# A change to a kernel

A Trainium2 kernel in raw Bass. Each change is traced through the code before it is run; then its result is given, and at the end why.

## The inputs

The reference program's inputs, by name, type and shape:

~~~text
L0_attn_x: float32 [16, 512, 128]
L0_attn_ln1_g: float32 [128]
L0_attn_ln1_b: float32 [128]
L0_attn_WQ: float32 [128, 128]
L0_attn_bQ: float32 [128]
L0_attn_WK: float32 [128, 128]
L0_attn_bK: float32 [128]
L0_attn_WV: float32 [128, 128]
L0_attn_bV: float32 [128]
L0_attn_WO: float32 [128, 128]
L0_attn_bO: float32 [128]
L0_attn_Wg: float32 [128, 128]
L0_attn_bg: float32 [128]
L0_attn_A: float32 [64]
L0_attn_Bw: float32 [128, 64]
L0_attn_Cw: float32 [64, 128]
L0_attn_ln2_g: float32 [128]
L0_attn_ln2_b: float32 [128]
L0_attn_W1: float32 [128, 512]
L0_attn_b1: float32 [512]
L0_attn_W2: float32 [512, 128]
L0_attn_b2: float32 [128]
L0_ffn_norm_weight: float32 [128]
L0_ffn_gate_weight: bfloat16 [8, 128]
L0_ffn_gate_bias: bfloat16 [8]
L0_ffn_mlp1_weight: bfloat16 [8, 256, 128]
L0_ffn_mlp1_bias: bfloat16 [8, 256]
L0_ffn_mlp2_weight: bfloat16 [8, 128, 128]
L0_ffn_mlp2_bias: bfloat16 [8, 128]
~~~

## The kernel

This version passes the check below. Parts that the changes do not touch are left out, as marked.

~~~python
from contextlib import ExitStack
import numpy as np
import concourse.bass as bass
from concourse import mybir
ALU = mybir.AluOpType
ACT = mybir.ActivationFunctionType
AX = mybir.AxisListType
F32 = mybir.dt.float32
BF16 = mybir.dt.bfloat16
B, T, D = 16, 512, 128
P = 128
NT = T // P
H, DH = 16, 8
NPAIR = H // 2
HG = 4
NG = H // HG
NCH = NG * NT
N = 64
DFF = 512
NJ = DFF // P
E, I = 8, 128
VW = 32
NPART = 3
SHIFT = 6 * DH
EPS = 1e-5
LIMIT, ALPHA = 7.0, 1.702
G_LIMIT = float(LIMIT / (1.0 + np.exp(-ALPHA * LIMIT)))
SCALE = float(1.0 / np.sqrt(np.float32(DH)))
NEG = -1e30
TIE = -1e-37
CONSTS = 4
class Signal:
    def __init__(self, sem, per):
        self.sem, self.per = sem, per
def build(nc, a, out):
    with ExitStack() as ctx:
        def sb(name, shape, dt=F32):
            return ctx.enter_context(nc.sbuf_tensor(name, shape, dt))
        def signal(name, per):
            return Signal(ctx.enter_context(nc.semaphore(name)), per)
        ps = ctx.enter_context(nc.psum_tensor("ps", [P, 8, 512], F32))
        def bank(k):
            return ps[:, k, :]
        def bank_t(k):
            return ps[:, k, :].rearrange("p (t d) -> p t d", t=NT)
        def bank_bf2(k):
            return ps[:, k, :].bitcast(BF16)[:, T:]
        def bank_bf(k):
            return ps[:, k, :].bitcast(BF16)[:, 0:T]
        ident = sb("ident", [P, P])
        identb = sb("identb", [P, P], BF16)
# ... lines 52 to 54 left out
        half = sb("half", [P, NT])
        zrow = sb("zrow", [NPART, T], BF16)
        wq, wk, wv, wo, wg = (sb(n, [P, P]) for n in ("wq", "wk", "wv", "wo", "wg"))
        bw = sb("bw", [P, P])
        cw = sb("cw", [P, P])
        ncw = sb("ncw", [P, P])
        w1 = sb("w1", [P, DFF])
        w2 = sb("w2", [P, NJ, P])
        cols = {n: sb(n, [P, 1]) for n in ("ln1_g", "ln1_b", "bQ", "bK", "ln2_g", "ln2_b")}
        b1c = sb("b1c", [P, NJ])
        acol = sb("acol", [P, 1])
        rows = {n: sb("row_" + n, [P, P]) for n in ("bV", "bg", "b2", "nw")}
        gbias_b = sb("gbias_b", [P, E], BF16)
        gbias = sb("gbias", [P, E])
        gw = sb("gw", [P, E], BF16)
        m1 = sb("m1", [P, E, 2, P], BF16)
        m2 = sb("m2", [P, E, P])
        mb_b = sb("mb_b", [P, E, 2], BF16)
        mbias = sb("mbias", [P, E, 2])
        b2st = sb("b2st", [P, P], BF16)
        xl = sb("xl", [P, 2, NT, D])
        stats = sb("stats", [P, NT, 6])
# ... lines 77 to 86 left out
        nfn = sb("nfn", [P, T], BF16)
        qp = sb("qp", [P, NPART, T], BF16)
        kp = sb("kp", [P, NPART, T], BF16)
        qr = sb("qr", [P, T])
        kr = sb("kr", [P, T])
# ... lines 92 to 98 left out
        mr = sb("mr", [P, NT, H])
        nm = sb("nm", [P, NT, NPART, H], BF16)
        nmT = sb("nmT", [NPART * H, T], BF16)
        NPT = 4
        pt = sb("pt", [P, NPT, HG, 2 * P])
# ... lines 104 to 126 left out
        s1 = sb("s1", [P, NT, D])
        x1 = sb("x1", [P, NT, D])
        x1b = sb("x1b", [P, NT, D])
        st2 = sb("st2", [P, NT, 6])
        mv2 = sb("mv2", [P, NT, 2])
        v2t = sb("v2t", [P, NT])
        r3 = sb("r3", [P, NT])
        h2 = sb("h2", [P, NT, D])
        h2T = sb("h2T", [P, T])
        hid = sb("hid", [P, NJ, T])
        sres = sb("sres", [P, NT, D])
        ga = sb("ga", [P, 2, T])
        warm = sb("warm", [P, NT])
        lin = sb("lin", [P, 2, T])
        gc = sb("gc", [P, 2, T])
        act_t = sb("act_t", [P, 3, T])
        cb = sb("cb", [P, NT, D], BF16)
        z = sb("z", [P, NT, D], BF16)
        zth = sb("zth", [P, NT, D])
        ob = sb("ob", [P, NT, D])
        blank_set = signal("blank_set", 1)
        va_set = signal("va_set", 1)
        stacks_set = signal("stacks_set", 1)
        ident_set = signal("ident_set", 1)
        masks_set = signal("masks_set", 1)
        weights_in = signal("weights_in", 1)
        experts_in = signal("experts_in", 1)
        pad_in = signal("pad_in", 1)
        expert_ps = signal("expert_ps", 1)
        expert_sb = signal("expert_sb", 1)
        consts = signal("consts", 1)
        x_in = signal("x_in", 16)
        xr_in = signal("xr_in", 16)
        xn_copied = signal("xn_copied", 16)
        xc_copied = signal("xc_copied", 16)
        stacks_in = signal("stacks_in", 16 * 6)
        qk_out = signal("qk_out", 16 * 6)
        nm_out = signal("nm_out", 16)
        shift_in = signal("shift_in", 16 * 2)
        out_st = signal("out_st", 16)
        stats_ok = signal("stats_ok", 2)
        mv_ok = signal("mv_ok", 1)
        r1_step = signal("r1_step", 2)
        r2_step = signal("r2_step", 4)
        xn_ok = signal("xn_ok", 2)
        xc_ok = signal("xc_ok", 1)
        sq_ok = signal("sq_ok", 2)
        rs_step = signal("rs_step", 2)
        h0_ok = signal("h0_ok", NT)
# ... lines 176 to 209 left out
        s1_ok = signal("s1_ok", 1)
        x1_ok = signal("x1_ok", 1)
        x1b_ok = signal("x1b_ok", 1)
        st2_ok = signal("st2_ok", 1)
        mv2_ok = signal("mv2_ok", 1)
        r3_step = signal("r3_step", 2)
        h2_ok = signal("h2_ok", 1)
        h2T_ps = signal("h2T_ps", 1)
        h2T_ok = signal("h2T_ok", 1)
        w1_ps = signal("w1_ps", NJ)
        hid_ok = signal("hid_ok", NJ)
        w2_ps = signal("w2_ps", 1)
        s_ok = signal("s_ok", 1)
        nfT_ps = signal("nfT_ps", 1)
        nfn_ok = signal("nfn_ok", 1)
# ... lines 225 to 241 left out
        y_ok = signal("y_ok", 1)
        w_ok = signal("w_ok", 1)
        ob_ok = signal("ob_ok", 1)
        spare = {}
        def apart(eng, b):
            if not isinstance(b, int):
                eng.sem_inc(spare[eng], 1)
        def set_spare(eng, name):
            spare[eng] = ctx.enter_context(nc.semaphore(name))
        def done(signal, batch, count=None):
            value = batch * signal.per + (signal.per if count is None else count)
            if isinstance(value, int) and value <= 0:
                return blank_set.sem, 1
            return signal.sem, value
        x_d = a["x"].rearrange("b (t p) d -> b p t d", p=P)
        o_d = out.rearrange("b (t p) d -> b p t d", p=P)
        def row_of(v):
            return v.rearrange("(o d) -> o d", o=1).broadcast_to([P, v.shape[0]])
        def col_of(v, n=1):
            return v.rearrange("(j p) -> p j", j=n)
        WEIGHTS = [
            (wq[:], a["WQ"]), (wk[:], a["WK"]), (wv[:], a["WV"]), (wo[:], a["WO"]), (wg[:], a["Wg"]),
            (w1[:], a["W1"]), (w2[:], a["W2"].rearrange("(j p) d -> p j d", j=NJ)),
            *((cols[n][:], col_of(a[n])) for n in cols),
            (b1c[:], col_of(a["b1"], NJ)), (acol[0:N, :], col_of(a["A"])),
            (rows["bV"][:], row_of(a["bV"])), (rows["bg"][:], row_of(a["bg"])),
            (rows["b2"][:], row_of(a["b2"])), (rows["nw"][:], row_of(a["norm_weight"])),
            (gbias_b[:], row_of(a["gate_bias"])), (gw[:], a["gate_weight"].rearrange("e h -> h e")),
            (mb_b[:], a["mlp1_bias"].rearrange("e (i s) -> i e s", s=2)),
        ]
        EXPERTS = [
            (m1raw[:], a["mlp1_weight"].rearrange("e (i s) h -> i e s h", s=2)),
            (m2raw[:], a["mlp2_weight"].rearrange("e h i -> h e i")),
        ]
        PADDED = [
            (bw[:, 0:N], a["Bw"]), (cw[0:N, :], a["Cw"]),
            (ncw[N:N + 1, :], a["bO"].rearrange("(o d) -> o d", o=1)),
            *((b2st[E * c:E * (c + 1), :], a["mlp2_bias"]) for c in range(NPART)),
        ]
        BLANKS = [
            (half[:], -0.5), (ident[:], 0.0), (identb[:], 0.0), (bw[:], 0.0), (cw[:], 0.0), (ncw[:], 0.0), (b2st[:], 0.0),
            (mask[:], 0.0), (tie[:], 0.0), (sel[:], 0.0),
        ]
        two_ones = float(np.array([0x3F803F80], np.uint32).view(np.float32)[0])
        LATER_BLANKS = [
            (kd[0][:].rearrange("p n t -> p (n t)").bitcast(F32), two_ones), (zrow[:], 0.0), (cp[:], 0.0),
            (qz[0][:], 0.0), (st[:], 0.0),
        ]
        ONES = [(st[N:N + 1], 1.0), *((va[:, i, :, :, DH:DH + 1], 1.0) for i in range(2))]
        ALL_BLANKS = len(BLANKS) + len(LATER_BLANKS)
        N_MASKS = 3 + NPART
        qk_d = nc.dram_tensor("qk_parts", (2, P, 6, T), BF16, kind="Internal").ap()
        nm_d = nc.dram_tensor("minus_maxima", (NPART * H, T), BF16, kind="Internal").ap()
        def at(tensor, b):
            return tensor[b] if isinstance(b, int) else tensor[bass.ds(b, 1)].rearrange("o p t d -> (o p) t d")
        block = ctx.enter_context(nc.Block())
        def schedule(eng, body):
            for b in range(-2, 2):
                body(b, b % 2)
            with eng.Fori(1, B // 2 - 1) as pair:
                body(2 * pair, 0)
                body(2 * pair + 1, 1)
            for b in range(B - 2, B + 1):
                body(b, b % 2)
        def has(b, lo=0):
            return not isinstance(b, int) or lo <= b < B
        def all_set(eng):
            for s, n in ((blank_set, ALL_BLANKS + len(ONES)), (va_set, 1), (ident_set, 2), (weights_in, 16 * len(WEIGHTS)),
                         (pad_in, 16 * len(PADDED)), (consts, CONSTS)):
                eng.wait_ge(s.sem, n)
        def start(b, which):
            return isinstance(b, int) and b == which
        @block.sync
        def _(sp):
            sp.dma_start(xl[:, 0], at(x_d, 0)).then_inc(x_in.sem, 16)
            for dst, src in WEIGHTS:
                sp.dma_start(dst, src, allow_slow_non_contiguous=True).then_inc(weights_in.sem, 16)
            sp.wait_ge(blank_set.sem, len(BLANKS))
            for dst, src in PADDED:
                sp.dma_start(dst, src).then_inc(pad_in.sem, 16)
            def body(b, q):
                if start(b, -2):
                    sp.wait_ge(*done(stats_ok, 0))
                    sp.dma_start(xl[:, 1], at(x_d, 1)).then_inc(x_in.sem, 16)
                elif has(b + 2) and not start(b, -1):
                    sp.wait_ge(*done(xn_ok, b))
                    sp.dma_start(xl[:, q], at(x_d, b + 2)).then_inc(x_in.sem, 16)
                if has(b - 1):
                    sp.wait_ge(*done(ob_ok, b - 1))
                    sp.dma_start(at(o_d, b - 1), ob[:]).then_inc(out_st.sem, 16)
                if has(b):
                    sp.dma_start(xr[:], at(x_d, b)).then_inc(xr_in.sem, 16)
                if start(b, -2):
                    all_set(sp)
                if has(b + 2):
                    sp.wait_ge(*done(stacks_in, b + 1))
                    for n, parts in enumerate((qp, kp)):
                        sp.wait_ge(*done(qklo_ok, b + 2, n + 1))
                        for first, count in ((0, 3), (3, 2), (5, 1)):
                            src = parts[:, 0:count] if n else \
                                parts[:, 3 - count:4 - count].to_broadcast([P, count, T])
                            sp.dma_start(qk_d[n, :, first:first + count], src).then_inc(qk_out.sem, 16)
                    if start(b, -1):
                        sp.wait_ge(stacks_set.sem, 2)
                    sp.wait_ge(*done(sT_ps, b))
                    sp.wait_ge(*done(qk_out, b + 2))
                    for par in range(2):
                        first = 64 * par
                        sp.dma_start(qz[q][first + SHIFT:first + SHIFT + NPART, :, par],
                                     zrow[:].unsqueeze(1).to_broadcast([NPART, NPAIR, T])).then_inc(stacks_in.sem, 16)
                        for n, dst in enumerate((qz[q][first:first + SHIFT, :, par], kd[q][first:first + SHIFT])):
                            src = qk_d[n].rearrange("(p two d) c t -> two (d c) p t", two=2, d=DH)[par]
                            sp.dma_start(dst, src).then_inc(stacks_in.sem, 16)
                if has(b + 1):
                    sp.wait_ge(*done(nmT_ok, b + 1))
                    sp.wait_ge(*done(shift_in, b))
                    sp.dma_start(nm_d, nmT[:]).then_inc(nm_out.sem, 16)
                    sp.wait_ge(*done(nm_out, b + 1))
                    for par in range(2):
                        sp.dma_start(qz[1 - q][64 * par + SHIFT:64 * par + SHIFT + NPART, :, par],
                                     nm_d.rearrange("(r p two) t -> two r p t", r=NPART, two=2)[par]).then_inc(shift_in.sem, 16)
                if has(b + 1):
                    sp.wait_ge(*done(xn_ok, b + 1))
                    sp.wait_ge(*done(x1_ok, b))
                    sp.dma_start(xnr[:], xn[:, 1 - q]).then_inc(xn_copied.sem, 16)
                    sp.wait_ge(*done(xc_ok, b + 1))
                    sp.wait_ge(*done(z_ok, b))
                    sp.dma_start(xcr[:], xc[:, 1 - q]).then_inc(xc_copied.sem, 16)
            schedule(sp, body)
            sp.wait_ge(*done(out_st, B - 1))
        @block.tensor
        def _(pe):
            pe.wait_ge(ident_set.sem, 2)
            pe.wait_ge(experts_in.sem, 16 * len(EXPERTS))
            for k in range(6):
                for c in range(4):
                    if k < 4:
                        src = m1raw[:, 2 * k + c // 2, c % 2, :]
                    else:
                        src = m2raw[:, 4 * (k - 4) + c, :]
                    mm = nc.tensor.transpose(bank_bf(k)[:, P * c:P * (c + 1)], src, identb[:])
                mm.then_inc(expert_ps.sem, 1)
            pe.wait_ge(weights_in.sem, 16 * len(WEIGHTS))
            pe.wait_ge(pad_in.sem, 16 * len(PADDED))
            def score_t(b, q, n):
                g, j = n // NT, n % NT
                if n == 0:
                    pe.wait_ge(*done(stacks_in, b))
                    pe.wait_ge(*done(shift_in, b))
                if n >= 2:
                    pe.wait_ge(*done(exp_ok, b, n - 1))
                else:
                    pe.wait_ge(*done(hid_ok, b - 1))
                    if isinstance(b, int) and b == 0:
                        for s in (st_ok, qkr_ok, v_ok):
                            pe.wait_ge(*done(s, b + 1))
                w_q = 2 * P if j < NT - 1 else P
                for pr in range(2):
                    p = 2 * g + pr
                    o = bank(2 * (n % 2) + pr).rearrange("p (r q) -> p r q", r=2)[:, :, 0:w_q]
                    mm = nc.tensor.matmul(o, kd[q][:, p, P * j:P * (j + 1)], qz[q][:, p, :, P * j:P * j + w_q],
                                          start=True, stop=True)
                mm.then_inc(sT_ps.sem, 1)
            def score(b, q, n, pr):
                g, i = n // NT, n % NT
# ... lines 407 to 415 left out
                for par in range(2):
                    nc.tensor.matmul(o[:, par, lo:], qz[q][:, p, par, P * i:P * (i + 1)],
                                     kd[q][:, p, P * (i - 1) + lo:P * (i + 1)], start=par == 0, stop=False,
                                     skip_group_check=True)
                nc.tensor.matmul(o[:, :, lo:], identb[:], mask[:, :, lo:], start=False, stop=True,
                                 skip_group_check=True).then_inc(s_ps.sem, 1)
            def values(b, q, n):
                g, j = n // NT, n % NT
# ... lines 424 to 432 left out
                for c in range(HG):
                    mm = nc.tensor.matmul(ps[32 * c:32 * (c + 1), 6, P * j:P * j + w_q], va[:, q, j, HG * g + c, :],
                                          pt[:, n % NPT, c, 0:w_q], start=j == 0, stop=True,
                                          skip_group_check=True)
                mm.then_inc(pv_ps.sem, 1)
            def turn_out(b, g):
                pe.wait_ge(*done(ot_ok, b, g + 1))
                if g == 0:
                    pe.wait_ge(*done(cb_ok, b - 1))
                else:
                    pe.wait_ge(*done(ao_ok, b, g))
                for t in range(NT):
                    mm = nc.tensor.transpose(bank_t(7)[:, t], ot[:, P * t:P * (t + 1)], ident[:])
                mm.then_inc(ott_ps.sem, 1)
            def turn4(k, src):
                for t in range(NT):
                    mm = nc.tensor.transpose(k[:, P * t:P * (t + 1)], src(t), identb[:] if src(t).dtype == BF16 else ident[:])
                return mm
            def body(b, q):
                main, nxt, nx2 = has(b), has(b + 1), has(b + 2)
                def turn_h0():
                    pe.wait_ge(*done(h0_ok, b + 2))
                    if main:
                        pe.wait_ge(*done(exp_ok, b, NCH))
                    else:
                        for s in (st_ok, qkr_ok, v_ok):
                            pe.wait_ge(*done(s, b + 1))
                    turn4(bank(0), lambda t: h0[:, t]).then_inc(hT_ps.sem, 1)
                def project_qk():
                    pe.wait_ge(*done(hT_ok, b + 2))
                    nc.tensor.matmul(bank(1), wq[:], hT[:], start=True, stop=True).then_inc(q_ps.sem, 1)
                    nc.tensor.matmul(bank(2), wk[:], hT[:], start=True, stop=True).then_inc(k_ps.sem, 1)
                def project_uv():
                    nc.tensor.matmul(bank(0), bw[:], hT[:], start=True, stop=True).then_inc(u_ps.sem, 1)
                    for t in range(NT):
                        mm = nc.tensor.matmul(bank_t(3)[:, t], hT[:, P * t:P * (t + 1)], wv[:], start=True, stop=True)
                    mm.then_inc(v_ps.sem, 1)
# ... lines 470 to 515 left out
                if nx2:
# ... lines 517 to 520 left out
                    for t in range(NT):
                        mm = nc.tensor.matmul(bank_t(5)[:, t], hT[:, P * t:P * (t + 1)], wg[:], start=True, stop=True)
                    mm.then_inc(g_ps.sem, 1)
                def up(e):
# ... lines 525 to 533 left out
                    for s in range(2):
                        nc.tensor.matmul(bank(k + s), m1[:, e, s], nfT[:, q], start=True, stop=True)
                    nc.tensor.matmul(bank(k + 2), sel[:, e], cT[:, q], start=True, stop=True).then_inc(up_ps.sem, 1)
                def down(e):
                    pe.wait_ge(*done(act_ok, b, e + 1))
                    for t in range(NT):
                        mm = nc.tensor.matmul(bank_t(7)[:, t], act_t[:, e % 3, P * t:P * (t + 1)], m2[:, e], start=False,
                                              stop=e == E - 1, skip_group_check=True)
                    mm.then_inc(down_ps.sem, 1)
                def router():
                    turn4(bank_bf(6), lambda t: nf[:, t]).then_inc(nfT_ps.sem, 1)
                def logits():
                    pe.wait_ge(*done(nfn_ok, b + 2))
                    for t in range(NT):
                        mm = nc.tensor.matmul(bank(6)[:, T // 2 + E * t:T // 2 + E * (t + 1)], nfn[:, P * t:P * (t + 1)], gw[:], start=True, stop=True)
                    mm.then_inc(lg_ps.sem, 1)
                def mlp_up(j):
                    if j == 0:
                        pe.wait_ge(*done(h2T_ok, b))
                    elif j == 1:
                        pe.wait_ge(*done(ga_ok, b, E - 1))
                    elif j == 3:
                        pe.wait_ge(*done(gc_ok, b, E - 1))
                    nc.tensor.matmul(bank((6, 0, 1, 2)[j]), w1[:, P * j:P * (j + 1)], h2T[:], start=True, stop=True).then_inc(w1_ps.sem, 1)
                if main:
                    pe.wait_ge(*done(nfT_ok, b))
                    up(0)
                    pe.wait_ge(*done(aoT_ok, b))
                    for t in range(NT):
                        mm = nc.tensor.matmul(bank_t(6)[:, t], aoT[:, P * t:P * (t + 1)], wo[:], start=False, stop=True,
                                              skip_group_check=True)
                    mm.then_inc(wo_ps.sem, 1)
                    up(1)
                    for t in range(NT):
                        nc.tensor.matmul(bank_t(7)[:, t], cT[:, q, P * t:P * (t + 1)], b2st[:], start=t == 0,
                                         stop=False, skip_group_check=True)
                    for e in range(2, E):
                        up(e)
# ... lines 572 to 575 left out
                        if nx2 and e == 4:
                            logits()
                        down(e - 2)
                        if e == 6:
                            pe.wait_ge(*done(h2_ok, b))
                            if nx2:
                                pe.wait_ge(*done(lg_ok, b + 2))
                            turn4(bank(6), lambda t: h2[:, t]).then_inc(h2T_ps.sem, 1)
                    mlp_up(0)
                    mlp_up(1)
                    mlp_up(2)
                    down(E - 2)
                    mlp_up(3)
                    down(E - 1)
                    for t in range(NT):
                        for j in range(NJ):
                            if t == 0:
                                pe.wait_ge(*done(hid_ok, b, j + 1))
                            mm = nc.tensor.matmul(bank_t(6)[:, t], hid[:, j, P * t:P * (t + 1)], w2[:, j], start=j == 0, stop=j == NJ - 1)
                    mm.then_inc(w2_ps.sem, 1)
                elif nx2:
                    pe.wait_ge(*done(nf_ok, b + 2))
                    pe.wait_ge(*done(lg_ok, b + 1))
                    router()
                    logits()
            set_spare(pe, "pe_waited")
            schedule(pe, body)
        @block.scalar
        def _(act):
            for dst, src in EXPERTS:
                act.dma_start(dst, src).then_inc(experts_in.sem, 16)
            for k in range(6):
                act.wait_ge(expert_ps.sem, k + 1)
                dst = m1[:, 2 * k:2 * k + 2].rearrange("p e s i -> p (e s i)") if k < 4 else \
                    m2[:, 4 * (k - 4):4 * (k - 3)].rearrange("p e d -> p (e d)")
                nc.scalar.activation(dst, bank_bf(k), ACT.Copy).then_inc(expert_sb.sem, 1)
            def body(b, q):
                main, nxt, nx2 = has(b), has(b + 1), has(b + 2)
                if has(b - 1):
                    act.wait_ge(*done(z_ok, b - 1))
                    act.wait_ge(*done(w_ok, b - 2))
                    nc.scalar.activation(zth[:], z[:], ACT.Tanh, scale=0.5).then_inc(zth_ok.sem, 1)
                if start(b, -1):
                    all_set(act)
                if nxt:
                    act.wait_ge(*done(gpre_ok, b + 1))
                    act.wait_ge(*done(x1_ok, b - 1))
                    nc.scalar.activation(gth[:, 1 - q], gpre[:], ACT.Tanh, scale=0.5).then_inc(gth_ok.sem, 1)
                def cast_x():
                    act.wait_ge(*done(xn_ok, b + 2))
                    act.wait_ge(*done(xc_copied, b))
                    nc.scalar.activation(xc[:, q], xn[:, q], ACT.Copy).then_inc(xc_ok.sem, 1)
                def norm_h(t):
                    act.wait_ge(*done(r2_step, b + 2))
                    act.wait_ge(*done(hT_ps, b + 1))
                    nc.scalar.activation(h0[:, t], xn[:, q, t], ACT.Copy, scale=r2[:, t:t + 1]).then_inc(h0_ok.sem, 1)
                def hT_in():
                    act.wait_ge(*done(hT_ps, b + 2))
                    act.wait_ge(*done(g_ps, b + 1))
                    nc.scalar.activation(hT[:], bank(0), ACT.Identity, bias=cols["ln1_b"][:], scale=cols["ln1_g"][:]).then_inc(hT_ok.sem, 1)
                def qk_in():
                    act.wait_ge(*done(qk_out, b + 1))
                    for n, (signal_ps, dst, bias) in enumerate(((q_ps, qp, "bQ"), (k_ps, kp, "bK"))):
                        act.wait_ge(*done(signal_ps, b + 2))
                        nc.scalar.activation(dst[:, 0], bank(1 + n), ACT.Identity, bias=cols[bias][:]).then_inc(qkhi_ok.sem, 1)
                if nx2 and not main:
                    cast_x()
                    for t in range(NT):
                        norm_h(t)
                    if start(b, -2):
                        act.wait_ge(weights_in.sem, 16 * len(WEIGHTS))
                    hT_in()
                    qk_in()
                if main:
                    nc.scalar.activation(warm[:], half[:], ACT.Exp)
                for n in range(NCH + 4):
                    if main and n < NCH:
# ... lines 653 to 657 left out
                        w_q = 2 * P if n % NT < NT - 1 else P
                        src = ps[:, 2 * (n % 2):2 * (n % 2) + 2, :].rearrange("p c (r q) -> p (c r) q", r=2)[:, :, 0:w_q]
                        nc.scalar.activation(pt[:, n % NPT, :, 0:w_q], src, ACT.Exp, scale=SCALE).then_inc(exp_ok.sem, 1)
                    if main and n >= 6 and (n - 6) % NT == 0:
                        g = (n - 6) // NT
# ... lines 663 to 674 left out
                    if main and n == NCH:
                        nc.scalar.activation(warm[:], half[:], ACT.Gelu_apprx_sigmoid)
                if nx2 and main:
                    qk_in()
                if nxt:
                    act.wait_ge(*done(nm_ps, b + 1))
                    act.wait_ge(*done(cT_ps, b + 1))
                    act.wait_ge(*done(shift_in, b))
                    nc.scalar.activation(nmT[:], bank_bf(5)[0:NPART * H, :], ACT.Copy).then_inc(nmT_ok.sem, 1)
                    act.wait_ge(*done(down_ps, b - 1))
                    nc.scalar.activation(cT[:, 1 - q], bank_bf2(5), ACT.Copy).then_inc(cT_ok.sem, 1)
                def router_in():
                    act.wait_ge(*done(nfT_ps, b + 2))
                    act.wait_ge(*done(nfT_ok, b + 1))
                    act.wait_ge(*done(lg_ps, b + 1))
                    nc.scalar.activation(nfn[:], bank_bf(6), ACT.Copy).then_inc(nfn_ok.sem, 1)
                if main:
# ... lines 692 to 694 left out
                    for e in range(E):
# ... lines 696 to 705 left out
                        if e == 6:
                            act.wait_ge(*done(h2T_ps, b))
                            act.wait_ge(*done(w1_ps, b - 1))
                            nc.scalar.activation(h2T[:], bank(6), ACT.Identity, bias=cols["ln2_b"][:], scale=cols["ln2_g"][:]).then_inc(h2T_ok.sem, 1)
                    for j, k in enumerate((6, 0, 1, 2)):
                        act.wait_ge(*done(w1_ps, b, j + 1))
                        if j == 0:
                            act.wait_ge(*done(w2_ps, b - 1))
                        nc.scalar.activation(hid[:, j], bank(k), ACT.Gelu, bias=b1c[:, j:j + 1]).then_inc(hid_ok.sem, 1)
                    act.wait_ge(*done(down_ps, b))
                    act.wait_ge(*done(z_ok, b - 1))
# ... lines 717 to 721 left out
        def _(dve):
            def finish(b, part):
                if part == 0:
                    dve.wait_ge(*done(zth_ok, b))
                    nc.vector.scalar_tensor_tensor(out=zth[:], in0=zth[:], scalar=1.0, in1=z[:], op0=ALU.add, op1=ALU.mult).then_inc(y_ok.sem, 1)
                else:
                    dve.wait_ge(*done(y_ok, b))
                    dve.wait_ge(*done(s_ok, b))
                    nc.vector.scalar_tensor_tensor(out=sres[:], in0=zth[:], scalar=0.5, in1=sres[:], op0=ALU.mult, op1=ALU.mult).then_inc(w_ok.sem, 1)
            def norm_stats(b, q, tiles):
                if tiles[0] == 0:
                    dve.wait_ge(*done(x_in, b))
                    dve.wait_ge(*done(mv_ok, b - 1))
                for t in tiles:
                    bn = nc.vector.bn_stats(stats[:, t], xl[:, q, t])
                bn.then_inc(stats_ok.sem, 1)
            def norm_moments(b):
                dve.wait_ge(*done(stats_ok, b))
                dve.wait_ge(*done(xn_ok, b - 1))
                apart(dve, b)
                for t in range(NT):
                    bn = nc.vector.bn_aggr(mv[:, t], stats[:, t])
                bn.then_inc(mv_ok.sem, 1)
            def norm_x(b, q, tiles):
                if tiles[0] == 0:
                    dve.wait_ge(*done(r1_step, b))
                    dve.wait_ge(*done(xn_copied, b - 2))
                for t in tiles:
                    ts = nc.vector.tensor_scalar(xn[:, q, t], xl[:, q, t], mv[:, t, 0:1], r1[:, t:t + 1], ALU.subtract, ALU.mult)
                ts.then_inc(xn_ok.sem, 1)
            def squares(b, q, tiles):
                if tiles[0] == 0:
                    dve.wait_ge(*done(xc_ok, b))
                    dve.wait_ge(*done(rs_step, b - 1))
                for t in tiles:
                    tr = nc.vector.tensor_tensor_reduce(junk[:, t], xc[:, q, t], xc[:, q, t], 1.0, 0.0, ALU.mult, ALU.add, sq[:, t:t + 1])
                tr.then_inc(sq_ok.sem, 1)
            def norm_f(b, q, tiles):
                if tiles[0] == 0:
                    dve.wait_ge(*done(rs_step, b))
                    dve.wait_ge(*done(nfT_ps, b - 1))
                for t in tiles:
                    ts = nc.vector.scalar_tensor_tensor(out=nf[:, t], in0=xc[:, q, t], scalar=rs[:, t:t + 1], in1=rows["nw"][:],
                                                        op0=ALU.mult, op1=ALU.mult)
                ts.then_inc(nf_ok.sem, 1)
            def route_rank(b):
                dve.wait_ge(*done(lg_ok, b))
                shape = [P, NT, E, E]
                nc.vector.tensor_tensor(dl[:], lg[:].unsqueeze(2).to_broadcast(shape), lg[:].unsqueeze(3).to_broadcast(shape),
                                        ALU.subtract).then_inc(route.sem, 1)
                nc.vector.tensor_reduce(lmax[:], lg[:], AX.X, ALU.max).then_inc(route.sem, 1)
                dve.wait_ge(*done(route, b, 2))
                nc.vector.tensor_tensor(bt[:], dl[:], tie[:].unsqueeze(1).to_broadcast(shape), ALU.is_gt).then_inc(route.sem, 1)
                nc.vector.tensor_tensor(ld[:], lg[:], lmax[:].unsqueeze(2).to_broadcast([P, NT, E]), ALU.subtract).then_inc(route.sem, 1)
                dve.wait_ge(*done(route, b, 4))
                nc.vector.tensor_reduce(rank[:], bt[:], AX.X, ALU.add).then_inc(route.sem, 1)
            def route_mix(b, part):
# ... lines 779 to 794 left out
                    nc.vector.tensor_tensor(cr[:], cmb[:], cp[:, :, 0:E], ALU.subtract).then_inc(route.sem, 1)
                else:
                    dve.wait_ge(*done(route, b, 11))
                    nc.vector.tensor_copy(cp[:, :, E:2 * E], cr[:]).then_inc(route.sem, 1)
                    dve.wait_ge(*done(route, b, 12))
                    nc.vector.tensor_tensor(cp[:, :, 2 * E:3 * E], cr[:], cp[:, :, E:2 * E], ALU.subtract).then_inc(route.sem, 1)
            for dst, value in BLANKS:
                nc.vector.memset(dst, value).then_inc(blank_set.sem, 1)
            norm_stats(0, 0, (0, 1))
            norm_stats(0, 0, (2, 3))
            norm_moments(0)
            for n, (dst, value) in enumerate(LATER_BLANKS):
                nc.vector.memset(dst, value).then_inc(blank_set.sem, 1)
                if n == 2:
                    norm_x(0, 0, (0, 1))
                    norm_x(0, 0, (2, 3))
            def later_setup():
                dve.wait_ge(blank_set.sem, ALL_BLANKS)
                dve.wait_ge(va_set.sem, 1)
                for dst, value in ONES:
                    nc.vector.memset(dst, value).then_inc(blank_set.sem, 1)
                dve.wait_ge(pad_in.sem, 16 * len(PADDED))
                nc.vector.tensor_scalar(ncw[0:N, :], cw[0:N, :], -1.0, None, ALU.mult).then_inc(consts.sem, 1)
                nc.vector.tensor_copy(mbias[:, :, 0:1], mb_b[:, :, 0:1]).then_inc(consts.sem, 1)
                nc.vector.tensor_scalar(mbias[:, :, 1:2], mb_b[:, :, 1:2], 1.0, None, ALU.add).then_inc(consts.sem, 1)
                nc.vector.tensor_copy(gbias[:], gbias_b[:]).then_inc(consts.sem, 1)
                all_set(dve)
            def body(b, q):
                main, nxt, nx2 = has(b), has(b + 1), has(b + 2)
                def logits_in():
                    dve.wait_ge(*done(lg_ps, b + 2))
                    dve.wait_ge(*done(route, b + 1))
                    nc.vector.tensor_tensor(lg[:], bank(6)[:, T // 2:T // 2 + NT * E].rearrange("p (t e) -> p t e", e=E),
                                            gbias[:].unsqueeze(1).to_broadcast([P, NT, E]), ALU.add).then_inc(lg_ok.sem, 1)
                def qk_rest():
                    for n, (hi, rest, bias) in enumerate(((qp, qr, "bQ"), (kp, kr, "bK"))):
                        dve.wait_ge(*done(qkhi_ok, b + 2, n + 1))
                        dve.wait_ge(*done(qklo_ok, b + 1, n + 1))
                        nc.vector.scalar_tensor_tensor(out=rest[:], in0=bank(1 + n), scalar=cols[bias][:], in1=hi[:, 0],
                                                       op0=ALU.add, op1=ALU.subtract).then_inc(qkr_ok.sem, 1)
                def v_in():
                    dve.wait_ge(*done(v_ps, b + 2))
                    dve.wait_ge(*done(pv_ps, b))
                    shape = [P, NT, H, DH]
                    nc.vector.tensor_tensor(va[:, q, :, :, 0:DH], bank_t(3).rearrange("p t (h v) -> p t h v", v=DH),
                                            rows["bV"][:].rearrange("p (h v) -> p h v", v=DH).unsqueeze(1).to_broadcast(shape), ALU.add).then_inc(v_ok.sem, 1)
                def recur():
                    dve.wait_ge(*done(u_ps, b + 2))
                    dve.wait_ge(*done(cw_ps, b))
                    nc.vector.tensor_tensor_scan(st[0:N, q], acol[0:N, :].to_broadcast([N, T]), bank(0)[0:N], 0.0, ALU.mult, ALU.add).then_inc(st_ok.sem, 1)
                if nx2 and not main:
                    if not start(b, -2):
# ... lines 847 to 853 left out
                    if start(b, -2):
                        dve.wait_ge(weights_in.sem, 16 * len(WEIGHTS))
                    norm_f(b + 2, q, (0, 1))
                    norm_f(b + 2, q, (2, 3))
# ... lines 858 to 862 left out
                for n in range(NCH + 5):
                    g, i = n // NT, n % NT
                    for pr in range(2):
                        step = 2 * n + pr
                        if nxt and n < NCH:
                            lo = 0 if i else P
                            dve.wait_ge(*done(s_ps, b + 1, step + 1))
                            if n == 0:
                                dve.wait_ge(*done(nm_step, b))
                            src = bank(4 + pr).rearrange("p (r k) -> p r k", r=2)[:, :, lo:]
                            h = HG * g + 2 * pr
                            nc.vector.tensor_reduce(mx[:, i, h:h + 2], src, AX.X, ALU.max).then_inc(mx_ok.sem, 1)
                        if has(b - 1) and step in (1, 3):
                            finish(b - 1, step // 2)
# ... lines 877 to 919 left out
                if nx2:
                    dve.wait_ge(*done(g_ps, b + 2))
                    dve.wait_ge(*done(gth_ok, b + 1))
                    nc.vector.tensor_tensor(gpre[:], bank_t(5), rows["bg"][:].unsqueeze(1).to_broadcast([P, NT, D]), ALU.add).then_inc(gpre_ok.sem, 1)
                if main:
                    def clip(e):
                        dve.wait_ge(*done(lin_ok, b, e + 1))
                        nc.vector.tensor_scalar(lin[:, e % 2], lin[:, e % 2], 1.0 - LIMIT, 1.0 + LIMIT, ALU.max, ALU.min).then_inc(clip_ok.sem, 1)
                    def gate(e):
                        dve.wait_ge(*done(ga_ok, b, e + 1))
                        dve.wait_ge(*(done(act_ok, b, e - 1) if e >= 2 else done(act_ok, b - 1)))
                        nc.vector.scalar_tensor_tensor(out=gc[:, e % 2], in0=ga[:, e % 2], scalar=G_LIMIT, in1=bank(3 * (e % 2) + 2),
                                                       op0=ALU.min, op1=ALU.mult).then_inc(gc_ok.sem, 1)
                    clip(0)
                    for e in range(E):
                        gate(e)
                        if e == 0:
                            dve.wait_ge(*done(wo_ps, b))
                            dve.wait_ge(*done(gth_ok, b))
                            dve.wait_ge(*done(x1b_ok, b - 1))
                            dve.wait_ge(*done(h2_ok, b - 1))
                            nc.vector.scalar_tensor_tensor(out=x1[:], in0=gth[:, q], scalar=1.0, in1=bank_t(6), op0=ALU.add, op1=ALU.mult).then_inc(t1_ok.sem, 1)
                        dve.wait_ge(*done(gc_ok, b, e + 1))
                        dve.wait_ge(*(done(down_ps, b, e - 2) if e >= 3 else done(down_ps, b - 1)))
                        dve.wait_ge(*done(clip_ok, b, e + 1))
                        nc.vector.tensor_tensor(act_t[:, e % 3], lin[:, e % 2], gc[:, e % 2], ALU.mult).then_inc(act_ok.sem, 1)
                        if e < E - 1:
                            clip(e + 1)
                        if e == 0:
                            dve.wait_ge(*done(t1_ok, b))
                            dve.wait_ge(*done(s1_ok, b))
                            nc.vector.scalar_tensor_tensor(out=x1[:], in0=x1[:], scalar=0.5, in1=s1[:], op0=ALU.mult, op1=ALU.add).then_inc(x1_ok.sem, 1)
                        if e == 1:
                            dve.wait_ge(*done(x1_ok, b))
                            for t in range(NT):
                                bn = nc.vector.bn_stats(st2[:, t], x1[:, t])
                            bn.then_inc(st2_ok.sem, 1)
                            dve.wait_ge(*done(st2_ok, b))
                            apart(dve, b)
                            for t in range(NT):
                                bn = nc.vector.bn_aggr(mv2[:, t], st2[:, t])
                            bn.then_inc(mv2_ok.sem, 1)
                        if nx2 and e == 4:
                            logits_in()
                elif nx2:
                    logits_in()
                if nx2:
                    dve.wait_ge(*done(nfn_ok, b + 2))
                    nc.vector.tensor_copy(nfT[:, q], nfn[:]).then_inc(nfT_ok.sem, 1)
                    if start(b, -2):
                        dve.wait_ge(masks_set.sem, N_MASKS)
                    route_rank(b + 2)
                if main:
                    dve.wait_ge(*done(cb_ok, b))
                    dve.wait_ge(*done(xc_copied, b))
                    nc.vector.tensor_tensor(z[:], xcr[:], cb[:], ALU.add).then_inc(z_ok.sem, 1)
                if main:
                    dve.wait_ge(*done(w2_ps, b))
# ... lines 978 to 983 left out
        def _(pool):
            pool.wait_ge(blank_set.sem, len(BLANKS))
            for m in (ident, identb):
                nc.gpsimd.affine_select(out=m[:], in_=m[:], compare_op=ALU.not_equal, fill=1.0, base=0, pattern=[[-1, P]],
                                        channel_multiplier=1).then_inc(ident_set.sem, 1)
            def masks():
                nc.gpsimd.affine_select(out=mask[:, :, 0:P], in_=mask[:, :, 0:P], compare_op=ALU.is_ge, fill=NEG, base=-1, pattern=[[0, 2], [1, P]],
                                        channel_multiplier=-1).then_inc(masks_set.sem, 1)
                nc.gpsimd.affine_select(out=mask[:, :, P:], in_=mask[:, :, P:], compare_op=ALU.is_ge, fill=NEG, base=0, pattern=[[0, 2], [-1, P]],
                                        channel_multiplier=1).then_inc(masks_set.sem, 1)
                nc.gpsimd.affine_select(out=tie[:], in_=tie[:], compare_op=ALU.is_ge, fill=TIE, base=0, pattern=[[-1, E], [1, E]],
                                        channel_multiplier=0).then_inc(masks_set.sem, 1)
                for c in range(NPART):
                    if c:
                        pool.wait_ge(masks_set.sem, 3 + c)
                    nc.gpsimd.affine_select(out=sel[:], in_=sel[:], compare_op=ALU.not_equal, fill=1.0, base=-E * c, pattern=[[-1, E], [0, P]],
                                            channel_multiplier=1).then_inc(masks_set.sem, 1)
            def inv_root(dst, tmp, src, scale, step, b, first, free):
                for s, sb_, c in free:
                    pool.wait_ge(*done(s, sb_, c))
                apart(pool, b)
                nc.gpsimd.tensor_scalar(tmp, src, scale, EPS, ALU.mult, ALU.add).then_inc(step.sem, 1)
                pool.wait_ge(*done(step, b, first + 1))
                nc.gpsimd.tensor_tensor(dst, tmp, half[:], ALU.pow).then_inc(step.sem, 1)
            def body(b, q):
                main, nxt, nx2 = has(b), has(b + 1), has(b + 2)
                for n in range(NCH + 1):
                    if main and n < NCH:
                        s = n % NPT
                        pool.wait_ge(*done(exp_ok, b, n + 1))
                        apart(pool, b)
                        sel1 = nc.gpsimd.affine_select(out=pt[:, s, :, 0:P], in_=pt[:, s, :, 0:P], compare_op=ALU.is_ge, fill=0.0, base=0,
                                                       pattern=[[0, HG], [1, P]], channel_multiplier=-1)
                        if n % NT < NT - 1:
                            sel1 = nc.gpsimd.affine_select(out=pt[:, s, :, P:], in_=pt[:, s, :, P:], compare_op=ALU.is_ge, fill=0.0, base=-1,
                                                           pattern=[[0, HG], [-1, P]], channel_multiplier=1)
                        sel1.then_inc(pt_ok.sem, 1)
                    if n == 1 and has(b - 1):
                        pool.wait_ge(*done(w_ok, b - 1))
                        pool.wait_ge(*done(xr_in, b - 1))
                        pool.wait_ge(*done(out_st, b - 2))
                        nc.gpsimd.tensor_tensor(ob[:], sres[:], xr[:], ALU.add).then_inc(ob_ok.sem, 1)
                    if nx2 and n == 4:
                        pool.wait_ge(*done(mv_ok, b + 2))
                        inv_root(r1[:], r1t[:], mv[:, :, 1], 1.0, r1_step, b + 2, 0, ((xn_ok, b + 1, None),))
                    if nx2 and n == 6:
                        pool.wait_ge(*done(r1_step, b + 2))
                        nc.gpsimd.tensor_tensor(vv[:], mv[:, :, 1], r1[:], ALU.mult).then_inc(r2_step.sem, 1)
                        pool.wait_ge(*done(r2_step, b + 2, 1))
                        nc.gpsimd.tensor_tensor(vt[:], vv[:], r1[:], ALU.mult).then_inc(r2_step.sem, 1)
                        pool.wait_ge(*done(r2_step, b + 2, 2))
                        inv_root(r2[:], v2t[:], vt[:], 1.0, r2_step, b + 2, 2, ((h0_ok, b + 1, None),))
                    if start(b, -2) and n == 10:
                        masks()
                        nc.gpsimd.memset(va[:], 0.0).then_inc(va_set.sem, 1)
                    if start(b, -1) and n == NCH:
                        nc.gpsimd.memset(kd[1][:].rearrange("p n t -> p (n t)").bitcast(F32), two_ones).then_inc(stacks_set.sem, 1)
                        nc.gpsimd.memset(qz[1][:], 0.0).then_inc(stacks_set.sem, 1)
                    if nx2 and n == 10:
                        pool.wait_ge(*done(sq_ok, b + 2))
                        inv_root(rs[:], sqm[:], sq[:], 1.0 / D, rs_step, b + 2, 0, ((nf_ok, b + 1, None),))
                if nx2:
                    for n, (parts, rest) in enumerate(((qp, qr), (kp, kr))):
                        pool.wait_ge(*done(qkr_ok, b + 2, n + 1))
                        apart(pool, b)
                        nc.gpsimd.tensor_scalar(parts[:, 1], rest[:], 1.0, 0.0, ALU.mult, ALU.add).then_inc(qkmid_ok.sem, 1)
                        pool.wait_ge(*done(qkmid_ok, b + 2, n + 1))
                        nc.gpsimd.tensor_tensor(parts[:, 2], rest[:], parts[:, 1], ALU.subtract).then_inc(qklo_ok.sem, 1)
                if main:
                    pool.wait_ge(*done(mv2_ok, b))
                    inv_root(r3[:], r3t[:], mv2[:, :, 1], 1.0, r3_step, b, 0, ((h2_ok, b - 1, None),))
                    pool.wait_ge(*done(r3_step, b))
                    pool.wait_ge(*done(h2T_ps, b - 1))
                    apart(pool, b)
                    for t in range(NT):
                        ts = nc.gpsimd.tensor_scalar(h2[:, t], x1[:, t], mv2[:, t, 0:1], r3[:, t:t + 1], ALU.subtract, ALU.mult)
                    ts.then_inc(h2_ok.sem, 1)
                    pool.wait_ge(*done(s_ok, b - 1))
                    nc.gpsimd.tensor_tensor(x1b[:], x1[:], rows["b2"][:].unsqueeze(1).to_broadcast([P, NT, D]), ALU.add).then_inc(x1b_ok.sem, 1)
            r3t = sb("r3t", [P, NT])
            set_spare(pool, "pool_waited")
            schedule(pool, body)
_NAMES = {
# ... lines 1067 to 1074 left out
def kernel(**inputs):
    import concourse.bacc as bacc
    from concourse.bass_utils import run_bass_kernel_spmd as run
    nc = bacc.Bacc("TRN2", target_bir_lowering=False, num_devices=1)
    arrays, args = {}, {}
    for short, name in _NAMES.items():
        v = np.ascontiguousarray(inputs[name])
        arrays[name] = v
        args[short] = nc.dram_tensor(name, v.shape, mybir.dt.from_np(v.dtype), kind="ExternalInput").ap()
    out = nc.dram_tensor("out", (B, T, D), F32, kind="ExternalOutput").ap()
    build(nc, args, out)
    return run(nc, [arrays], core_ids=[0]).results[0]["out"]
~~~

## The check

Each version is built for the chip and then run in the instruction-level simulator with its race detector on. The run must end, and the outputs must be finite and agree with the reference within bounds. A version can fail by a data race, a semaphore race, a deadlock, NaN or inf, wrong values, a read of memory that it has not written, or a refusal by the build. The simulator fills memory that was never written with NaN and refuses most reads of bytes that still belong to an earlier tile.

## Change 1, to the kernel above

~~~diff
--- before.py
+++ after.py
@@ -151,7 +151,7 @@
         masks_set = signal("masks_set", 1)
         weights_in = signal("weights_in", 1)
         experts_in = signal("experts_in", 1)
-        pad_in = signal("pad_in", 1)
+        later_weights_in = signal("later_weights_in", 1)
         expert_ps = signal("expert_ps", 1)
         expert_sb = signal("expert_sb", 1)
         consts = signal("consts", 1)
@@ -260,26 +260,25 @@
         def col_of(v, n=1):
             return v.rearrange("(j p) -> p j", j=n)
         WEIGHTS = [
-            (wq[:], a["WQ"]), (wk[:], a["WK"]), (wv[:], a["WV"]), (wo[:], a["WO"]), (wg[:], a["Wg"]),
+            (wq[:], a["WQ"]), (wk[:], a["WK"]), (bw[:, 0:N], a["Bw"]), (wv[:], a["WV"]), (wg[:], a["Wg"]),
+            *((cols[n][:], col_of(a[n])) for n in ("ln1_g", "ln1_b", "bQ", "bK")), (acol[0:N, :], col_of(a["A"])),
+            (rows["bV"][:], row_of(a["bV"])), (rows["bg"][:], row_of(a["bg"])), (rows["nw"][:], row_of(a["norm_weight"])),
+        ]
+        LATER_WEIGHTS = [
+            (gw[:], a["gate_weight"].rearrange("e h -> h e")), (gbias_b[:], row_of(a["gate_bias"])),
+            (mb_b[:], a["mlp1_bias"].rearrange("e (i s) -> i e s", s=2)), (cw[0:N, :], a["Cw"]), (wo[:], a["WO"]),
+            (ncw[N:N + 1, :], a["bO"].rearrange("(o d) -> o d", o=1)),
+            *((b2st[E * c:E * (c + 1), :], a["mlp2_bias"]) for c in range(NPART)),
             (w1[:], a["W1"]), (w2[:], a["W2"].rearrange("(j p) d -> p j d", j=NJ)),
-            *((cols[n][:], col_of(a[n])) for n in cols),
-            (b1c[:], col_of(a["b1"], NJ)), (acol[0:N, :], col_of(a["A"])),
-            (rows["bV"][:], row_of(a["bV"])), (rows["bg"][:], row_of(a["bg"])),
-            (rows["b2"][:], row_of(a["b2"])), (rows["nw"][:], row_of(a["norm_weight"])),
-            (gbias_b[:], row_of(a["gate_bias"])), (gw[:], a["gate_weight"].rearrange("e h -> h e")),
-            (mb_b[:], a["mlp1_bias"].rearrange("e (i s) -> i e s", s=2)),
+            *((cols[n][:], col_of(a[n])) for n in ("ln2_g", "ln2_b")),
+            (b1c[:], col_of(a["b1"], NJ)), (rows["b2"][:], row_of(a["b2"])),
         ]
         EXPERTS = [
             (m1raw[:], a["mlp1_weight"].rearrange("e (i s) h -> i e s h", s=2)),
             (m2raw[:], a["mlp2_weight"].rearrange("e h i -> h e i")),
         ]
-        PADDED = [
-            (bw[:, 0:N], a["Bw"]), (cw[0:N, :], a["Cw"]),
-            (ncw[N:N + 1, :], a["bO"].rearrange("(o d) -> o d", o=1)),
-            *((b2st[E * c:E * (c + 1), :], a["mlp2_bias"]) for c in range(NPART)),
-        ]
         BLANKS = [
-            (half[:], -0.5), (ident[:], 0.0), (identb[:], 0.0), (bw[:], 0.0), (cw[:], 0.0), (ncw[:], 0.0), (b2st[:], 0.0),
+            (half[:], -0.5), (ident[:], 0.0), (identb[:], 0.0), (bw[:, N:], 0.0), (cw[N:, :], 0.0), (ncw[:], 0.0), (b2st[:], 0.0),
             (mask[:], 0.0), (tie[:], 0.0), (sel[:], 0.0),
         ]
         two_ones = float(np.array([0x3F803F80], np.uint32).view(np.float32)[0])
@@ -307,7 +306,7 @@
             return not isinstance(b, int) or lo <= b < B
         def all_set(eng):
             for s, n in ((blank_set, ALL_BLANKS + len(ONES)), (va_set, 1), (ident_set, 2), (weights_in, 16 * len(WEIGHTS)),
-                         (pad_in, 16 * len(PADDED)), (consts, CONSTS)):
+                         (later_weights_in, 16 * len(LATER_WEIGHTS)), (consts, CONSTS)):
                 eng.wait_ge(s.sem, n)
         def start(b, which):
             return isinstance(b, int) and b == which
@@ -315,10 +314,10 @@
         def _(sp):
             sp.dma_start(xl[:, 0], at(x_d, 0)).then_inc(x_in.sem, 16)
             for dst, src in WEIGHTS:
-                sp.dma_start(dst, src, allow_slow_non_contiguous=True).then_inc(weights_in.sem, 16)
+                sp.dma_start(dst, src).then_inc(weights_in.sem, 16)
             sp.wait_ge(blank_set.sem, len(BLANKS))
-            for dst, src in PADDED:
-                sp.dma_start(dst, src).then_inc(pad_in.sem, 16)
+            for dst, src in LATER_WEIGHTS:
+                sp.dma_start(dst, src, allow_slow_non_contiguous=True).then_inc(later_weights_in.sem, 16)
             def body(b, q):
                 if start(b, -2):
                     sp.wait_ge(*done(stats_ok, 0))
@@ -382,7 +381,6 @@
                     mm = nc.tensor.transpose(bank_bf(k)[:, P * c:P * (c + 1)], src, identb[:])
                 mm.then_inc(expert_ps.sem, 1)
             pe.wait_ge(weights_in.sem, 16 * len(WEIGHTS))
-            pe.wait_ge(pad_in.sem, 16 * len(PADDED))
             def score_t(b, q, n):
                 g, j = n // NT, n % NT
                 if n == 0:
@@ -594,6 +592,7 @@
                             mm = nc.tensor.matmul(bank_t(6)[:, t], hid[:, j, P * t:P * (t + 1)], w2[:, j], start=j == 0, stop=j == NJ - 1)
                     mm.then_inc(w2_ps.sem, 1)
                 elif nx2:
+                    pe.wait_ge(later_weights_in.sem, 16 * len(LATER_WEIGHTS))
                     pe.wait_ge(*done(nf_ok, b + 2))
                     pe.wait_ge(*done(lg_ok, b + 1))
                     router()
@@ -813,7 +812,7 @@
                 dve.wait_ge(va_set.sem, 1)
                 for dst, value in ONES:
                     nc.vector.memset(dst, value).then_inc(blank_set.sem, 1)
-                dve.wait_ge(pad_in.sem, 16 * len(PADDED))
+                dve.wait_ge(later_weights_in.sem, 16 * len(LATER_WEIGHTS))
                 nc.vector.tensor_scalar(ncw[0:N, :], cw[0:N, :], -1.0, None, ALU.mult).then_inc(consts.sem, 1)
                 nc.vector.tensor_copy(mbias[:, :, 0:1], mb_b[:, :, 0:1]).then_inc(consts.sem, 1)
                 nc.vector.tensor_scalar(mbias[:, :, 1:2], mb_b[:, :, 1:2], 1.0, None, ALU.add).then_inc(consts.sem, 1)
@@ -939,6 +938,11 @@
                             dve.wait_ge(*done(x1b_ok, b - 1))
                             dve.wait_ge(*done(h2_ok, b - 1))
                             nc.vector.scalar_tensor_tensor(out=x1[:], in0=gth[:, q], scalar=1.0, in1=bank_t(6), op0=ALU.add, op1=ALU.mult).then_inc(t1_ok.sem, 1)
+                        if e == 1:
+                            dve.wait_ge(*done(x1_ok, b))
+                            for t in range(NT):
+                                bn = nc.vector.bn_stats(st2[:, t], x1[:, t])
+                            bn.then_inc(st2_ok.sem, 1)
                         dve.wait_ge(*done(gc_ok, b, e + 1))
                         dve.wait_ge(*(done(down_ps, b, e - 2) if e >= 3 else done(down_ps, b - 1)))
                         dve.wait_ge(*done(clip_ok, b, e + 1))
@@ -950,10 +954,6 @@
                             dve.wait_ge(*done(s1_ok, b))
                             nc.vector.scalar_tensor_tensor(out=x1[:], in0=x1[:], scalar=0.5, in1=s1[:], op0=ALU.mult, op1=ALU.add).then_inc(x1_ok.sem, 1)
                         if e == 1:
-                            dve.wait_ge(*done(x1_ok, b))
-                            for t in range(NT):
-                                bn = nc.vector.bn_stats(st2[:, t], x1[:, t])
-                            bn.then_inc(st2_ok.sem, 1)
                             dve.wait_ge(*done(st2_ok, b))
                             apart(dve, b)
                             for t in range(NT):
~~~

### Trace

1. Hunks in order.
- `pad_in` becomes `later_weights_in`, one semaphore for one.
- `WEIGHTS`, `PADDED` become `WEIGHTS`, `LATER_WEIGHTS`; `bw[:, 0:N]` joins the first list.
- `BLANKS` narrows `bw` to `bw[:, N:]` and `cw` to `cw[N:, :]`.
- `all_set` uses the new semaphore and list.
- SP: `WEIGHTS` loses `allow_slow_non_contiguous`; the later list gains it.
- PE: the `pad_in` wait goes; a `later_weights_in` wait enters the `elif nx2` branch.
- DVE `later_setup`: the wait is exchanged.
- DVE, e == 1: the wait on `x1_ok` and four `bn_stats` into `st2` move ahead of the `act_t` multiply.

2. Is any load lost or doubled? Old: 22 in `WEIGHTS` (5 matrices, 2, 6 columns, 2, 4 rows, 2, 1) and 6 in `PADDED`, 28 in all. New first list: wq, wk, bw, wv, wg, four columns, acol, bV, bg, nw = 13. New later list: gw, gbias_b, mb_b, cw, wo, ncw, three of b2st, w1, w2, ln2_g, ln2_b, b1c, b2 = 15. Sum 28, each destination once. Waits are for 208 and 240, full counts, so no partial DMA count can satisfy them. Both come from `len` of the lists.

3. Does the early `bw` DMA collide with a memset? It is issued before `sp.wait_ge(blank_set.sem, len(BLANKS))`. It writes columns 0 to 63, bytes 0 to 255 of each row. The memset `(bw[:, N:], 0.0)` writes bytes 256 to 511. No byte is shared. All 128 columns still get a writer. For `cw`, rows 0 to 63 come from DMA and rows 64 to 127 from the memset, which starts at partition 64. `ncw[N:N+1]` and `b2st` lie under full memsets, yet their DMAs are behind the SP wait for all 10 blanks.

4. The PE reads the whole of `bw[:]` in `project_uv` at b = -2. Who orders the memset half, now that `pad_in` is not awaited? The PE's first line is `pe.wait_ge(ident_set.sem, 2)`. Both increments come from Pool selects issued after `pool.wait_ge(blank_set.sem, len(BLANKS))`. Ten increments mean every memset of `BLANKS` has completed, `bw[:, N:]` included. The DMA half is behind `pe.wait_ge(weights_in.sem, 208)`. Both halves are ordered.

5. Which other operands does the PE read at b = -2 before its new wait? The printed matmuls take wq, wk, bw, wv and wg, all in the first list. `gw` is read by `logits()`, called after `pe.wait_ge(later_weights_in.sem, 240)` in the same branch. `wo`, `w1`, `w2` and `b2st` are read only under `main`, b >= 0, after that wait on the same queue. The readers of `cw` and `ncw` lie in lines left out (470 to 515). `recur` for b+2 waits on `cw_ps` of b, so the matmul of batch b likely stands in body b, and then no such matmul has work at b = -2; at b = -1 the wait has passed. `ncw` also needs `consts`, whose waits did not change.

6. ACT: at b = -2, `hT_in` reads ln1_g and ln1_b and `qk_in` reads bQ and bK, behind `act.wait_ge(weights_in.sem, ...)`; all four are in the first list. ln2, b1c and mbias are read under `main`, after `all_set(act)` at b = -1, which now includes 240 on the later semaphore.

7. DVE: at b = -2, `norm_f` reads `rows["nw"]` behind the `weights_in` wait. `qk_rest`, `v_in`, `recur` and the `gpre` sum read bQ, bK, bV, acol and bg, again all early. `gbias_b` and `mb_b` moved to the later list. Their readers are the `tensor_copy` and `tensor_scalar` lines in `later_setup`, after `dve.wait_ge(later_weights_in.sem, ...)`. The call of `later_setup` is left out and unchanged; the body closes with `all_set(dve)`, which covers `consts`.

8. Pool never waits for weights itself, yet reads `rows["b2"]` for `x1b`. For b = 0 it first waits `mv2_ok`, incremented by DVE after `all_set(dve)`, which holds the later wait. The order carries over.

9. Can the new waits close a cycle? `later_weights_in` needs SP to pass `blank_set` 10. Those ten are the first instructions on DVE and wait for nothing. SP issues all 15 loads before its `body(-2)`. So the wait on the PE before `router()` depends on nothing the PE produces. At b = -1 it is already met.

10. With the PE free earlier, do PSUM banks 0 to 5 still belong to the expert transposes? `turn_h0` waits `h0_ok` of batch 0, and ACT issues `norm_h` after its six copies out of those banks. The Trainium skill's page "ScalarE: Activation LUTs" gives no ordering rule, but its "PSUM — Partial Sum Buffer" page says ScalarE's queue is strict FIFO. Banks 1, 2 and the rest follow `hT_ok`. Nothing here depended on `pad_in`.

11. Does any entry of the first list need the dropped flag? The matrices and `bw` have unit last step; `row_of` repeats rows with unit last step. `col_of` with n = 1 gives a one-column source: partition step 1, last dim count 1 (nominal step 128 for a 128-element vector). Those with a strided last dim, gw and b1c, went to the list that keeps the flag; mb_b, ln2_g and ln2_b have it too. With partition step 1 and a last dim of one element the source is one contiguous run in DRAM, so it should not count as non-contiguous. How the builder judges a count of 1 is not shown; this remains a residual risk for ln1_g, ln1_b, bQ, bK and acol.

12. The moved `bn_stats`. At e == 0 the final `x1` write increments `x1_ok`. At e == 1 the order is gate(1), wait `x1_ok`, four `bn_stats`, then `gc_ok` and the multiply, clip(2), wait `st2_ok`, `apart`, `bn_aggr`. Could `x1_ok` block gate(1)'s dependants? Its producer is earlier on the same queue and its `s1_ok` wait has been passed, so no. The VectorE page warns that same-engine read-after-write needs a semaphore: `x1_ok` covers x1 and `st2_ok` covers st2.

13. Is `st2` still being read by the last batch's `bn_aggr`? For b = 1, DVE waits `h2_ok` of 0 at e == 0; Pool raised that after `mv2_ok` of 0, which the last aggregate carries. The same wait and `x1b_ok` protect x1 before its next write. The same holds for a pair body in the loop, b = 2 and 3, and for b = 15. `apart` still sits directly between the wait and `bn_aggr`. One `st2_ok` increment per batch remains.

14. Weighing: no byte lost its ordering. The riskiest new access is the PE read of `bw[:, N:]` without `pad_in`, closed by `pe.wait_ge(ident_set.sem, 2)` through Pool's `blank_set` wait. Second is gbias_b, closed by the wait in `later_setup`. What remains is a possible build refusal of the one-element columns without the flag. The forecast is a pass.

Verdict before the run: it passes the check (chance of passing: 85 in 100).

### Result

The version passed the check.

## Why change 1 passed

A near version failed with a data race:

~~~text
RaceCondition: Single-core race (core 0)
READ(gw) without proper synchronization with prior op WRITE(gw) that updates later_weights_in to 16, but this READ only waited on later_weights_in >= 0. The prior op is SDMA packets on HWDGE queue of SP (qSPDynamicHW) engines 0,1,2,3,4,5,6,7,8,9,10,11,12,13,14,15 (#14 on engine 0).
Prior Instruction I-67 :  SP DMACopy wait:S[blank_set]>=10 out=[dt.bfloat16@gw_set:[[8, 128], [1, 8], [1, 1]]] in=[dt.bfloat16@L0_ffn_gate_weight_set:[[1, 128], [128, 8], [1, 1]]] queue=qSPDynamicHW mode=Copy oob_is_err=True cce_op=AluOpType.bypass single_packet=False ant_dge_precooked=True  update:S[later_weights_in]+=16
[cut]
~~~

From that version to this one:

~~~diff
--- before.py
+++ after.py
@@ -593,4 +593,5 @@
                     mm.then_inc(w2_ps.sem, 1)
                 elif nx2:
+                    pe.wait_ge(later_weights_in.sem, 16 * len(LATER_WEIGHTS))
                     pe.wait_ge(*done(nf_ok, b + 2))
                     pe.wait_ge(*done(lg_ok, b + 1))
~~~

The easiest place to break was the PE's first read of `gw` at b = -2. Before the change, `gw` was in `WEIGHTS`, and `pe.wait_ge(weights_in.sem, 16 * len(WEIGHTS))` covered it. The change moves it to `LATER_WEIGHTS`, whose loads raise another semaphore, so that wait no longer says anything about it.

`logits()` multiplies by `gw[:]` after waiting only on `nfn_ok`. At b = -2 `done(lg_ok, -1)` turns into a wait on `blank_set`, and the chain through `nf_ok` and `nfn_ok` passes no printed wait on the later loads. The added `pe.wait_ge(later_weights_in.sem, 16 * len(LATER_WEIGHTS))` stands before `router()` and `logits()` and asks for 15 x 16 = 240, every load of the list in full.

The near version lacks just that line. Its message names a read of `gw` that "only waited on later_weights_in >= 0" against the SP DMA that raises the semaphore to 16. The batch is not named; the first `logits()` at b = -2 is likely. The rule, from the message and the DMA page, is that a DMA's data counts as landed for a reader ordered after its full completion count; this read, as the message puts it, had only waited on later_weights_in >= 0.

The other half of the move holds by `pe.wait_ge(ident_set.sem, 2)`, which orders the `bw[:, N:]` memset through Pool's `blank_set` wait.

On a chip. No chip run of this version is shown, and a pass in the simulator leaves that open.

The trace in hindsight. The forecast was right. Step 5 decided it: it found `gw` read by `logits()` after the new wait. Step 9 added that the wait for 240 closes no cycle. Recounted: 22 + 6 = 28 loads before, 13 + 15 = 28 after, counts 208 and 240. Step 14 ranked `bw[:, N:]` and then `gbias_b` as riskiest, while the near run failed on `gw`. Step 5's bound for the `cw` reader, step 6's `mbias` readers and step 7's place for the `later_setup` call rested on left-out lines; the pass reports no race there. Step 11's doubt is settled: the build took the one-element column loads without the flag.

To carry over. When loads are split between two semaphores, list for each engine its first read of every moved buffer, start-up batches included, and find a wait on the new semaphore's full count before it. A start-up wait that `done` turns into `blank_set` orders none of those loads.
